# A change to a kernel

A Trainium2 kernel in raw Bass. Each change is traced through the code before it is run; then its result is given, and at the end why.

## The inputs

From the reference program:

~~~python
kernel_name = 'mk_seq_preln_d1_jaxref_r8_da3bb0'
~~~

The reference program's inputs, by name, type and shape:

~~~text
L0_attn_x: float32 [8, 512, 128]
L0_attn_Wq: float32 [128, 128]
L0_attn_bq: float32 [128]
L0_attn_Wk: float32 [128, 128]
L0_attn_bk: float32 [128]
L0_attn_Wv: float32 [128, 128]
L0_attn_bv: float32 [128]
L0_attn_Wo: float32 [128, 128]
L0_attn_bo: float32 [128]
L0_ffn_Wg_s: float32 [256, 128]
L0_ffn_Wu_s: float32 [256, 128]
L0_ffn_Wd_s: float32 [128, 256]
L0_ffn_Wg: float32 [8, 256, 128]
L0_ffn_Wu: float32 [8, 256, 128]
L0_ffn_Wd: float32 [8, 128, 256]
L0_ffn_Wr: float32 [8, 128]
L0_ffn_rb: float32 [8]
~~~

## The kernel

This version passes the check below. Parts that the changes do not touch are left out, as marked.

~~~python
from contextlib import ExitStack
import numpy as np
import concourse.bass as bass
from concourse import mybir
ALU = mybir.AluOpType
ACT = mybir.ActivationFunctionType
AX = mybir.AxisListType
F32 = mybir.dt.float32
F16 = mybir.dt.float16
U32 = mybir.dt.uint32
I32 = mybir.dt.int32
P = 128
ROWS, SEQ, DM = 8, 512, 128
HEADS, DK = 16, 8
GROUPS, PER = 4, 4
TT = SEQ // P
EXP, HID, CH = 9, 256, 2
ROUTED = EXP - 1
PAD = ROUTED + 6
EPS = 1e-5
GRID = 128.0
MAGIC_K, MAGIC_Q = 1.5 * 2.0 ** 15, 2.0 ** 15
KSCALE = 8.0
QSCALE = (GRID / KSCALE) * 30.0 / (np.sqrt(DK) * 2.0 * np.pi)
SIN_SCALE = -float(np.nextafter(np.float32(2.0 * np.pi / GRID), np.float32(0.0)))
PAIRS = HEADS // 2
SUM_ROW, BACK_ROW = 24, 25
def two_halves(hi, lo):
    bits = np.array([lo, hi], np.float16).view(np.float32)
    return float(bits[0])
TWO_MAGIC_Q = two_halves(MAGIC_Q, MAGIC_Q)
TWO_MAGIC_K = two_halves(MAGIC_K, MAGIC_K)
TWO_BACK_K = -two_halves(-MAGIC_K, -MAGIC_K)
XSCALE, WSCALE = 256.0, 64.0
HSCALE = 16.0
UNSCALE = 1.0 / (XSCALE * WSCALE)
DOWN_UNSCALE = 1.0 / (HSCALE * WSCALE)
WCOLS = 2 * HID + CH * DM
PIECES = WCOLS // P
GU_PIECES, D_PIECES = range(2 * CH), range(2 * CH, PIECES)
TO_WHOLE = 1.5 * 2.0 ** 23
SLOTS = 2 * GROUPS * TT
UNITS = SLOTS // 2
RING = 4
LAG = 4
LAST_SUMS = {0: 14, 2: 15}
TAIL = ROWS * SLOTS
TAIL_SUMS = {0: 14, 1: 15}
S_XT1, S_COPYX1, S_Q, S_SCALEQ, S_K, S_SCALEK, S_V = 1, 2, 3, 4, 8, 9, 11
S_QHI, S_QLO, S_KHI, S_KLO, S_PLACEV, S_KNEG = 5, 6, 10, 12, 13, 13
S_STOREQ, S_LOADQ, S_STOREK, S_LOADK = 7, 12, 14, 20
S_STATS1, S_AGGR1, S_POW1, S_APPLY1, S_ADDBO = 27, 28, 28, 29, 31
S_COPYO, S_OUT, S_RES, S_STATS2, S_AGGR2, S_POW2, S_APPLY2, S_XHI, S_XLO = 3, 6, 7, 8, 9, 9, 11, 14, 15
S_XT2, S_COPYX2, S_ROUTE, S_LOGIT, S_TANH, S_TOP, S_CHOOSE = 16, 17, 19, 20, 20, 21, 22
S_PREFIX, S_DISPATCH, S_SCATTER = 23, 24, 27
E_COPYO, E_OUT, E_RES, E_POW2, E_APPLY2, E_XHI, E_XLO = 1, 4, 5, 6, 8, 11, 13
E_XT2, E_COPYX2, E_ROUTE, E_LOGIT, E_TANH, E_TOP, E_CHOOSE = 16, 17, 20, 21, 21, 23, 25
E_TILES = 26
PLACE_AT = {1: 2, 3: 3, 9: 4, 11: 5, 17: 6, 19: 7}
FIRST_SHIFT = 2
DVE_COPIES = (0, 1, 2)
PREP_FIRST, PREP_EVERY = 12, 4
ROUTE_GROUPS = [(0, 1), (2, 3), (4, 5), (6,)]
DENSE = 7
GROUP_OF = {j: g for g, rows in enumerate(ROUTE_GROUPS) for j in rows}
GTILES = [2 * TT * len(rows) + ROUTED - 1 for rows in ROUTE_GROUPS]
MAXT = max(GTILES)
MAXN = TT * max(len(rows) for rows in ROUTE_GROUPS)
XT, GR, HR, HB, YR = 3, 2, 2, 4, 4
BATCH = 23
SETS = 3
def token_tile(g, j, t):
    return MAXN - TT * len(ROUTE_GROUPS[g]) + TT * ROUTE_GROUPS[g].index(j) + t
def scatter_slot(g, k):
    return SLOTS * (ROUTE_GROUPS[g][-1] + 1) + S_SCATTER + k + k // 2
SCATTERS = [2 * TT * len(rows) for rows in ROUTE_GROUPS]
SHARED, SPARSE, FULL = "shared", "sparse", "full"
def plan():
    shared = [(SLOTS * (j + 1) + S_COPYX2 + 3, (SHARED, j, t, None, 1)) for j in range(ROWS - 1) for t in range(TT)]
    sparse = [(scatter_slot(g, SCATTERS[g]) + 8, (SPARSE, g, i, None, 1)) for g in range(len(ROUTE_GROUPS)) for i in range(GTILES[g])]
    jobs, slots = [], []
    for a in range(SLOTS + 1, TAIL, 2):
        queue = sparse if sparse and sparse[0][0] <= a else shared
        if queue and queue[0][0] <= a:
            jobs.append(queue.pop(0)[1])
            slots.append(a)
    def in_twos(queue):
        out = []
        while queue:
            ready, (kind, row, t, e, _) = queue.pop(0)
            two = t % 2 == 0 and bool(queue) and queue[0][1][:3] == (kind, row, t + 1)
            if two:
                queue.pop(0)
            out.append((ready, (kind, row, t, e, 2 if two else 1)))
        return out
    sparse, late = in_twos(sparse), [job for _, job in in_twos(shared)]
    dense = [(SHARED, DENSE, t, None, 2) for t in range(0, TT, 2)] + [(FULL, DENSE, t, e, 2) for t in range(0, TT, 2) for e in range(ROUTED)]
    a = TAIL
    while sparse or late or dense:
        if sparse and sparse[0][0] <= a:
            jobs.append(sparse.pop(0)[1])
        elif late:
            jobs.append(late.pop(0))
        elif a >= TAIL + E_TILES and dense:
            jobs.append(dense.pop(0))
        else:
            a += 2
            continue
        slots.append(a)
        a += 2
    return jobs, slots
JOBS, GU_SLOT = plan()
NJ = len(JOBS)
GU_MAIN = sum(a < TAIL for a in GU_SLOT)
def down_slots():
    out = []
    for d, a in enumerate(GU_SLOT):
        if d < GU_MAIN and a + 6 >= TAIL:
            a = TAIL if a + 6 <= TAIL + 1 else out[-1] + 2
        else:
            a = a + 6
        out.append(max(a, out[-1]) if out else a)
    return out
D_SLOT = down_slots()
def down_homes():
    out = ["up"] * (GU_MAIN - 1) + ["gate"]
    for a in D_SLOT[GU_MAIN:]:
        out.append("r" if a >= TAIL + E_CHOOSE + 4 and out[-1] == "o" else "o")
    return out
D_HOME = down_homes()
ROUTED_JOBS = [d for d, job in enumerate(JOBS) if job[0] == SPARSE]
RANK = {d: r for r, d in enumerate(ROUTED_JOBS)}
LAST_JOB = {}
for _d, _job in enumerate(JOBS):
    LAST_JOB[_job[:2]] = _d
END = D_SLOT[-1] + 1
def batches():
    return [(g, a, min(a + BATCH, GTILES[g])) for g in range(len(ROUTE_GROUPS)) for a in range(0, GTILES[g], BATCH)]
BATCHES = batches()
LOADS = [(g, k, min(2, GTILES[g] - k)) for g in range(len(ROUTE_GROUPS)) for k in range(0, GTILES[g], 2)]
def load_of(d):
    _, g, t, _, _ = JOBS[d]
    return LOADS.index((g, t - t % 2, min(2, GTILES[g] - t + t % 2)))
LAST_OF_LOAD = {load_of(d): d for d in ROUTED_JOBS}
def row_slots():
    out = []
    for n, (g, _, _) in enumerate(LOADS):
        a = scatter_slot(g, SCATTERS[g]) + 1
        if n >= XT:
            a = max(a, GU_SLOT[LAST_OF_LOAD[n - XT]] + 1)
        out.append(max(a, out[-1]) if out else a)
    return out
ROW_SLOT = row_slots()
Y_SLOT = [D_SLOT[d] + 1 for d in ROUTED_JOBS]
LAST_RANK = [RANK[LAST_JOB[SPARSE, g]] for g in range(len(ROUTE_GROUPS))]
def gather_slots():
    taken = {scatter_slot(g, k) for g in range(len(ROUTE_GROUPS)) for k in range(SCATTERS[g])}
    out = []
    for g in range(len(ROUTE_GROUPS)):
        a, mine = Y_SLOT[LAST_RANK[g]] + 6, []
        while len(mine) < SCATTERS[g]:
            near = [a + d in taken for d in (-2, -1, 0, 1, 2)]
            if not (near[2] or near[0] and near[1] or near[1] and near[3] or near[3] and near[4]):
                mine.append(a)
                taken.add(a)
            a += 1
        out.append(mine)
    return out
GATHER_SLOT = gather_slots()
GATHERS_BEFORE = [sum(SCATTERS[:g]) for g in range(len(ROUTE_GROUPS))]
def combine_slot(g, row):
    last = GATHER_SLOT[g][2 * TT * (row + 1) - 1]
    if g == len(ROUTE_GROUPS) - 1:
        return last + 6
    return max(last + 8, TAIL + 16) if last + 8 >= TAIL else last + 8
END = max(END, combine_slot(len(ROUTE_GROUPS) - 1, 0) + TT + 3)
HI_ACT = [d for d in range(NJ) if d >= GU_MAIN]
_gathering = {a for slots in GATHER_SLOT for a in slots}
LO_DVE = [d for d in HI_ACT if GU_SLOT[d] + 2 in _gathering or GATHER_SLOT[-1][-1] <= GU_SLOT[d] <= GATHER_SLOT[-1][-1] + 3]
HI_DVE = [d for d in range(NJ) if d not in HI_ACT]
LO_POOL = [d for d in range(NJ) if d not in LO_DVE]
Y_ACT = [d for d in ROUTED_JOBS if D_SLOT[d] >= TAIL]
READ_DVE = [d for d in range(NJ) if d not in Y_ACT]
def at(slots):
    found = {}
    for i, a in enumerate(slots):
        found.setdefault(a, []).append(i)
    return found
GU_AT, D_AT = at(GU_SLOT), at(D_SLOT)
ROWS_AT, Y_AT = at(ROW_SLOT), at(Y_SLOT)
def first_use(g, first):
    return next(a for a, job in zip(GU_SLOT, JOBS) if job[:2] == (SPARSE, g) and job[2] + job[4] > first)
BATCH_AT = at([first_use(g, first) - 2 for g, first, _ in BATCHES])
TURNED = 6
for _j in range(ROWS - TURNED):
    assert GU_SLOT[LAST_JOB[SHARED, _j]] < SLOTS * (_j + TURNED + 1) + S_XT2
def scatters_at(a):
    return [(g, k // (2 * TT), k // 2 % TT, k % 2) for g in range(len(ROUTE_GROUPS))
            for k in range(SCATTERS[g]) if scatter_slot(g, k) == a]
def gathers_at(a):
    return [(g, k // (2 * TT), k // 2 % TT, k % 2) for g in range(len(ROUTE_GROUPS))
            for k, slot in enumerate(GATHER_SLOT[g]) if slot == a]
def combines_at(a):
    return [(g, row) for g, rows in enumerate(ROUTE_GROUPS) for row in range(len(rows)) if combine_slot(g, row) == a]
def combined_rows(g, row):
    return sum(len(rows) for rows in ROUTE_GROUPS[:g]) + row + 1
def prep_at(a):
    e, off = divmod(a - PREP_FIRST, PREP_EVERY)
    return e if 0 <= e < EXP and off == 0 else None
def sine_attention_moe_kernel(nc, x, wq, bq, wk, bk, wv, bv, wo, bo, wgu, wd, wr, rb, ident, out):
    with ExitStack() as ctx:
        def sb(name, shape, dt=F32):
            return ctx.enter_context(nc.sbuf_tensor(name, shape, dt))
        def ps(name, shape):
            return ctx.enter_context(nc.psum_tensor(name, shape, F32))
        def sem(name):
            return ctx.enter_context(nc.semaphore(name))
        def sems(name, n):
            return [sem(f"{name}{i}") for i in range(n)]
        def dram(name, shape, dt):
            return nc.dram_tensor(name, shape, dt, kind="Internal").ap()
        score = [ps(f"score{i}", [P, 2, SEQ]) for i in range(2)]
        tile_ps = ps("tile_ps", [P, 2, SEQ])
        o_ps, r_ps = (ps(n, [P, SEQ]) for n in ("o_ps", "r_ps"))
        sets = [tile_ps, score[0], score[1]]
        g_ps, d_ps = tile_ps[:, 0, :], tile_ps[:, 1, :]
        x_all = sb("x_all", [P, ROWS * TT * DM])
        keys = [sb(f"keys{i}", [P, PAIRS, SEQ], F16) for i in range(2)]
        queries = [sb(f"queries{i}", [P, PAIRS, SEQ], F16) for i in range(2)]
        magic, magic_sum, magic_back, two_back = (sb(n, [P, 1]) for n in ("magic", "magic_sum", "magic_back", "two_back"))
        vals = [sb(f"vals{i}", [P, TT, HEADS * 32]) for i in range(2)]
        attn = [sb(f"attn{i}", [P, PER, SEQ]) for i in range(RING)]
        wq_s, wk_s, wv_s, wo_s, id_s = (sb(n, [P, DM]) for n in ("wq_s", "wk_s", "wv_s", "wo_s", "id_s"))
        id16, upper, ones = (sb(n, [P, P], F16) for n in ("id16", "upper", "ones"))
        bv_s, bo_s = sb("bv_s", [P, DM]), sb("bo_s", [P, DM])
        bq_s, bk_s, bqs, bks = (sb(n, [P, 1]) for n in ("bq_s", "bk_s", "bqs", "bks"))
        wr_s, wr64, rb_s = sb("wr_s", [P, ROUTED]), sb("wr64", [P, ROUTED]), sb("rb_s", [P, ROUTED])
        wr_hi, wr_lo = sb("wr_hi", [P, ROUTED], F16), sb("wr_lo", [P, ROUTED], F16)
        stats = [sb(f"stats{i}", [P, TT, 6]) for i in range(2)]
        mv = [sb(f"mv{i}", [P, TT, 2]) for i in range(2)]
        var_eps = [sb(f"var_eps{i}", [P, TT]) for i in range(2)]
        rstd = [sb(f"rstd{i}", [P, TT]) for i in range(2)]
        minus_half = sb("minus_half", [P, TT])
        xn, xs = sb("xn", [P, TT, DM]), sb("xs", [P, TT, DM])
        xn_t = sb("xn_t", [P, SEQ])
        qf, kf = sb("qf", [P, SEQ]), sb("kf", [P, SEQ])
        q_parts, k_parts, k_minus = (sb(n, [P, 2, SEQ], F16) for n in ("q_parts", "k_parts", "k_minus"))
        o_t = sb("o_t", [P, SEQ])
        x_pack = [sb(f"x_pack{i}", [P, TT, 2 * DM], F16) for i in range(4)]
        x2_t = [sb(f"x2_t{i}", [P, 2 * SEQ], F16) for i in range(TURNED)]
        first_q, first_k = (x2_t[i][:, :].rearrange("p (h t) -> p h t", h=2) for i in range(2))
        put_q_hi, put_q_lo, put_k_hi, put_k_lo = (
            x_pack[i][:, :, :].rearrange("p t n -> p (t n)").rearrange("p (j m) -> p j m", j=PAIRS) for i in range(4))
        q_rest, k_rest = sb("q_rest", [P, 1]), sb("k_rest", [P, 1])
        w_hi, w_lo = ([sb(f"{n}{k}", [P, EXP, P], F16) for k in range(PIECES)] for n in ("w_hi", "w_lo"))
        xt = [sb(f"xt{i}", [P, 2, 2 * P], F16) for i in range(XT)]
        gate = [sb(f"gate{i}", [P, 2 * HID]) for i in range(GR)]
        hid = [sb(f"hid{i}", [P, 2 * HID]) for i in range(HR)]
# ... lines 259 to 274 left out
        before = sb("before", [P, ROUTED])
# ... lines 276 to 308 left out
        cleared, scattered, gathered = sem("cleared"), sem("scattered"), sems("gathered", 3)
        xt_loaded, y_stored = sems("xt_loaded", XT), sems("y_stored", YR)
        gu_done, gate_ready, hid_ready, hi_by_dve, hi_by_act, lo_by_pool, lo_by_dve, down_done, d_read, y_copied = (
            sem(n) for n in ("gu_done", "gate_ready", "hid_ready", "hi_by_dve", "hi_by_act", "lo_by_pool", "lo_by_dve", "down_done", "d_read", "y_copied"))
        half_summed, combined, out_stored = sem("half_summed"), sem("combined"), sem("out_stored")
        def x_row(b):
            return x_all[:, b * TT * DM:(b + 1) * TT * DM]
        def x_tile(b, t):
            return x_all[:, (b * TT + t) * DM:(b * TT + t + 1) * DM]
        block = ctx.enter_context(nc.Block())
        def in_chunks(half):
            return half.rearrange("p (c n) -> p c n", c=CH)
        def gu_banks(d):
            if d < GU_MAIN:
                return in_chunks(g_ps[:, 0:HID]), in_chunks(g_ps[:, HID:2 * HID])
            mine = sets[(d - GU_MAIN + 1) % SETS]
            n = JOBS[d][4]
            return tuple(in_chunks(mine[:, k, 0:n * HID]) for k in range(2))
        def first_ring(size):
            return (GU_MAIN % (2 * size) + 1) // 2
        def buffer_of(size, d):
            if d < GU_MAIN:
                return d % (2 * size) // 2
            return (d - GU_MAIN + first_ring(size)) % size
        def cells(ring, d):
            mine = ring[buffer_of(len(ring), d)]
            if d < GU_MAIN:
                return in_chunks(mine[:, d % 2 * HID:(d % 2 + 1) * HID])
            return in_chunks(mine[:, 0:JOBS[d][4] * HID])
        def last_in_cells(size, d):
            if d < GU_MAIN:
                return d - 2 * size if d >= 2 * size else None
            return max(i for i in range(d) if buffer_of(size, i) == buffer_of(size, d))
        def d_bank(d):
            home = {"up": d_ps, "gate": g_ps, "o": o_ps[:, :], "r": r_ps[:, :]}[D_HOME[d]]
            return home[:, 0:JOBS[d][4] * DM]
        def own(e):
            return ROUTED if e == 0 else e - 1
        def wait_hi(engine, d):
            if d in HI_ACT:
                engine.wait_ge(hi_by_act, HI_ACT.index(d) + 1)
            else:
                engine.wait_ge(hi_by_dve, HI_DVE.index(d) + 1)
        def wait_lo(engine, d):
            if d in LO_DVE:
                engine.wait_ge(lo_by_dve, LO_DVE.index(d) + 1)
            else:
                engine.wait_ge(lo_by_pool, LO_POOL.index(d) + 1)
        def wait_read(engine, d):
            if d in Y_ACT:
                engine.wait_ge(y_copied, Y_ACT.index(d) + 1)
            else:
                engine.wait_ge(d_read, READ_DVE.index(d) + 1)
        def back_rows(g, row):
            return 2 * MAXN if g == len(ROUTE_GROUPS) - 1 else row * 2 * TT
        def gathers_of(g, row):
            return gathered[2 if g == len(ROUTE_GROUPS) - 1 else row]
        def scattered_by(g):
            return 16 * (GATHERS_BEFORE[g] + SCATTERS[g])
        @block.sync
        def _(sync):
            x_tiles = x.rearrange("b (t p) d -> p b t d", p=P)
            out_rows = out.rearrange("b (t p) d -> p b t d", p=P)
            def load_x(b, loaded):
                sync.dma_start(x_row(b).rearrange("p (t d) -> p t d", t=TT), x_tiles[:, b]).then_inc(loaded, 16)
# ... lines 374 to 387 left out
            def load_heads(tile, three, four, pairs, loaded):
                for i in range(2):
                    for row, n, store in ((0, 3, three), (32, 4, four)):
                        heads = store.rearrange("(j i d) g t -> i (d g) j t", j=PAIRS, i=2)
                        row += 64 * i
                        sync.dma_start(tile[row:row + DK * n, pairs, :], heads[i][:, pairs, :]).then_inc(loaded, 16)
            def load_queries(n):
                sync.wait_ge(q_stored, 64 * n)
                if n == 1:
                    sync.wait_ge(magic_rows, 2)
                load_heads(queries[n % 2], q_three, q_four, slice(0, PAIRS), q_loaded)
            def load_keys(n):
                sync.wait_ge(k_stored, 64 * n)
                load_heads(keys[n % 2], k_three, k_four, slice(0, PAIRS), k_loaded)
# ... lines 402 to 408 left out
            def load_rows(n):
                g, tile, count = LOADS[n]
                sync.wait_ge(scattered, scattered_by(g))
                if n >= XT:
                    sync.wait_ge(gu_done, LAST_OF_LOAD[n - XT] + 1)
                sync.dma_start_transpose(xt[n % XT][:, :, 0:count * P],
                                         x_sorted[g % 2][tile * P:(tile + count) * P, :]).then_inc(xt_loaded[n % XT], 16)
            def clear(i):
                sync.wait_ge(zeroed, 1)
                sync.dma_start(x_sorted[i].rearrange("(t p) n -> p t n", p=P),
                               zeros[:, :].unsqueeze(1).broadcast_to([P, MAXT, 2 * DM])).then_inc(cleared, 16)
# ... lines 420 to 428 left out
            def store_row(j, count):
                sync.wait_ge(combined, count)
                sync.dma_start(out_rows[:, j], x_row(j).rearrange("p (t d) -> p t d", t=TT)).then_inc(out_stored, 16)
            def store_last(t):
                wait_read(sync, JOBS.index((FULL, DENSE, t, ROUTED - 1, 2)))
                sync.dma_start(out_rows[:, DENSE, t:t + 2], x_all[:, (DENSE * TT + t) * DM:(DENSE * TT + t + 2) * DM].rearrange("p (t d) -> p t d", t=2)).then_inc(out_stored, 16)
            load_x(0, ld_x0)
# ... lines 436 to 442 left out
            for a in range(END + 1):
# ... lines 444 to 455 left out
                if b + 1 < ROWS:
                    if ahead == S_STOREQ:
                        store_q(b + 1)
                    if ahead == S_LOADQ:
                        load_queries(b + 1)
                    if ahead == S_STOREK:
                        store_k(b + 1)
                    if ahead == S_LOADK:
                        load_keys(b + 1)
                e = prep_at(a - 3)
# ... lines 466 to 469 left out
                for t in range(0, TT, 2):
                    if D_SLOT[JOBS.index((FULL, DENSE, t, ROUTED - 1, 2))] == a:
                        store_last(t)
            sync.wait_ge(out_stored, 16 * (ROWS - 1 + TT // 2))
# ... lines 474 to 478 left out
        def _(pe):
# ... lines 480 to 490 left out
            def project_q(n, bank):
                pe.wait_ge(xt_ready, n + 1)
                pe.matmul(bank, wq_s[:, :], xn_t[:, :], start=True, stop=True).then_inc(q_done, 1)
            def project_k(n, bank):
                if n:
                    pe.wait_ge(qf_ready, n + 1)
                if n >= 2:
                    pe.wait_ge(x1_done, n - 1)
                pe.matmul(bank, wk_s[:, :], xn_t[:, :], start=True, stop=True).then_inc(k_done, 1)
# ... lines 500 to 569 left out
            def ranks(g):
                last = ROUTE_GROUPS[g][-1]
                t0 = token_tile(g, ROUTE_GROUPS[g][0], 0)
                picked = mask[g % 2]
                pe.wait_ge(mask_ready, last + 1)
                pe.wait_ge(logit_ready, last + 1)
                pe.matmul(r_ps[:, t0 * ROUTED:(MAXN + 1) * ROUTED], upper[:, :],
                          picked[:, t0:MAXN + 1, :].rearrange("p t e -> p (t e)"), start=True, stop=False, skip_group_check=True)
# ... lines 578 to 591 left out
            def piece(d, m, part):
                kind, row, t, e, _ = JOBS[d]
                if kind == SPARSE:
                    return part[:, :, :].rearrange("p e n -> p (e n)")[:, bass.ds(place_of[row, t + m], P)]
                return part[:, own(e + 1 if kind == FULL else 0), :]
# ... lines 597 to 606 left out
            def gate_up(d):
                kind, row, t, e, n = JOBS[d]
                if kind == SPARSE:
                    load = load_of(d)
                    first = t % 2 * P
                    pe.wait_ge(xt_loaded[load % XT], 16 * (load // XT + 1))
                    halves = [xt[load % XT][:, half, first:first + n * P] for half in range(2)]
                else:
                    pe.wait_ge(x2t_ready, row + 1)
# ... lines 616 to 645 left out
            def down(d):
# ... lines 647 to 654 left out
                if D_HOME[d] in D_HOME[:d]:
                    wait_read(pe, d - 1 - D_HOME[:d][::-1].index(D_HOME[d]))
                look_ahead(d, D_PIECES)
                his, los = cells(hid_hi, d), cells(hid_lo, d)
# ... lines 659 to 669 left out
            def put_heads(bank, hi_place, lo_place, pair, halves):
                pe.matmul(bank, hi_place[:, pair, :], halves[:, 0, :], start=True, stop=False)
                pe.matmul(bank, lo_place[:, pair, :], halves[:, 1, :], start=False, stop=True).then_inc(put_done, 1)
            def put_keys(pair, bank):
                put_heads(bank, put_k_hi, put_k_lo, pair, first_k)
            def put_queries(pair, bank):
                put_heads(bank, put_q_hi, put_q_lo, pair, first_q)
# ... lines 677 to 692 left out
            for a in range(END + 1):
# ... lines 694 to 722 left out
                if b + 1 < ROWS:
                    if ahead == S_XT1:
                        xt1(b + 1)
                    if ahead == S_Q:
                        project_q(b + 1, r_ps[:, :])
                    if ahead == S_K:
                        project_k(b + 1, r_ps[:, :])
                    if ahead == S_V:
                        project_v(b + 1, r_ps[:, :])
                if 1 <= b < ROWS:
                    if s == S_OUT:
                        project_out(b - 1)
                    if s == S_XT2:
                        xt2(b - 1)
                    if s == S_ROUTE:
                        route(b - 1)
                    if s == S_PREFIX and b - 1 in GROUP_OF and ROUTE_GROUPS[GROUP_OF[b - 1]][-1] == b - 1:
                        ranks(GROUP_OF[b - 1])
                if tail == E_XT2:
# ... lines 742 to 745 left out
        def _(act):
            def copy_xt(n):
                act.wait_ge(xt1_done, n + 1)
                if n:
                    act.wait_ge(v_done, n)
                act.activation(xn_t[:, :], r_ps[:, :], ACT.Copy).then_inc(xt_ready, 1)
            def scale_q(n, bank):
                act.wait_ge(q_done, n + 1)
                if n:
                    act.wait_ge(q_split, n)
                act.activation(qf[:, :], bank, ACT.Identity, bias=bqs[:, 0:1], scale=float(QSCALE)).then_inc(qf_ready, 1)
            def scale_k(n, bank):
                act.wait_ge(k_done, n + 1)
                if n:
                    act.wait_ge(k_split, n)
                act.activation(kf[:, :], bank, ACT.Identity, bias=bks[:, 0:1], scale=KSCALE).then_inc(kf_ready, 1)
# ... lines 762 to 768 left out
            def copy_o(j):
                act.wait_ge(summed, j * UNITS + UNITS)
                if j:
                    act.wait_ge(y_done, j)
                act.activation(o_t[:, :], o_ps[:, :], ACT.Copy).then_inc(o_ready, 1)
            def copy_x2(j):
                act.wait_ge(xt2_done, j + 1)
                act.activation(x2_t[j % TURNED][:, :], r_ps[:, :].bitcast(F16), ACT.Copy).then_inc(x2t_ready, 1)
            def tanh_half(j):
                act.wait_ge(logit_ready, j + 1)
                act.activation(tanh_z[:, :, :], logit[:, :, :], ACT.Tanh, scale=0.5).then_inc(tanh_ready, 1)
            def silu(d):
                act.wait_ge(gu_done, d + 1)
                if d >= GR:
                    act.wait_ge(hid_ready, d - GR + 1)
                act.activation(in_chunks(gate[d % GR][:, 0:JOBS[d][4] * HID]), gu_banks(d)[0], ACT.Silu, scale=UNSCALE).then_inc(gate_ready, 1)
            def hidden_hi(d):
                act.wait_ge(hid_ready, d + 1)
                act.wait_ge(down_done, last_in_cells(HB, d) + 1)
                act.activation(cells(hid_hi, d), cells(hid, d), ACT.Copy).then_inc(hi_by_act, 1)
            def copy_y(d):
                r, n = RANK[d], JOBS[d][4]
                act.wait_ge(down_done, d + 1)
                if r >= YR:
                    act.wait_ge(y_stored[r % YR], 16 * (r // YR))
                act.activation(y_sb[r % YR][:, 0:n * DM], d_bank(d), ACT.Copy).then_inc(y_copied, 1)
# ... lines 795 to 810 left out
            for a in range(END + 1):
# ... lines 812 to 824 left out
                if b + 1 < ROWS:
                    if ahead == S_COPYX1 and b not in DVE_COPIES:
                        copy_xt(b + 1)
                    if ahead == S_SCALEQ and b not in DVE_COPIES:
                        scale_q(b + 1, r_ps[:, :])
                    if ahead == S_SCALEK and b not in DVE_COPIES:
                        scale_k(b + 1, r_ps[:, :])
                if 1 <= b < ROWS:
                    if s == S_COPYO and b not in DVE_COPIES:
                        copy_o(b - 1)
                    if s == S_COPYX2 and b not in DVE_COPIES:
                        copy_x2(b - 1)
                    if s == S_TANH:
                        tanh_half(b - 1)
                if tail == E_COPYO:
# ... lines 840 to 845 left out
        def _(dve):
            def norm_stats(n, which):
                for t in range(TT):
                    ins = dve.bn_stats(stats[which][:, t, :], x_tile(n, t))
                ins.then_inc(stats_done[which], 1)
            def copy_xt(n):
                dve.wait_ge(xt1_done, n + 1)
                dve.wait_ge(v_done, n)
                dve.tensor_copy(xn_t[:, :], r_ps[:, :]).then_inc(xt_ready, 1)
            def scale_q(n):
                dve.wait_ge(q_done, n + 1)
                dve.wait_ge(q_split, n)
                dve.wait_ge(bias_ready, 2)
                dve.tensor_scalar(qf[:, :], r_ps[:, :], float(QSCALE), bqs[:, 0:1], ALU.mult, ALU.add).then_inc(qf_ready, 1)
            def scale_k(n):
                dve.wait_ge(k_done, n + 1)
                dve.wait_ge(k_split, n)
                dve.wait_ge(bias_ready, 2)
                dve.tensor_scalar(kf[:, :], r_ps[:, :], KSCALE, bks[:, 0:1], ALU.mult, ALU.add).then_inc(kf_ready, 1)
            def copy_o(j):
                dve.wait_ge(summed, j * UNITS + UNITS)
                if j:
                    dve.wait_ge(y_done, j)
                dve.tensor_copy(o_t[:, :], o_ps[:, :]).then_inc(o_ready, 1)
            def copy_x2(j):
                dve.wait_ge(xt2_done, j + 1)
                dve.tensor_copy(x2_t[j % TURNED][:, :], r_ps[:, :].bitcast(F16)).then_inc(x2t_ready, 1)
# ... lines 873 to 889 left out
            def norm_second(n, tiles):
                dve.wait_ge(rstd_ready[1], n + 1)
                for t in tiles:
                    ins = dve.tensor_scalar(xs[:, t, :], x_tile(n, t), mv[1][:, t, 0:1], rstd[1][:, t:t + 1], ALU.subtract, ALU.mult)
                ins.then_inc(xs_ready, 1)
# ... lines 895 to 903 left out
            def q_hi(n):
                dve.wait_ge(qf_ready, n + 1)
                if n >= 2:
                    dve.wait_ge(q_stored, 64 * (n - 1))
                halves = q_parts if n else first_q
                dve.tensor_copy(halves[:, 0, :], qf[:, :]).then_inc(q_hi_ready, 1)
            def q_lo(n):
                dve.wait_ge(q_hi_ready, n + 1)
                halves = q_parts if n else first_q
                dve.tensor_tensor(halves[:, 1, :], qf[:, :], halves[:, 0, :], ALU.subtract).then_inc(q_split, 1)
            def k_hi(n):
                dve.wait_ge(kf_ready, n + 1)
                if n >= 2:
                    dve.wait_ge(k_stored, 64 * (n - 1))
                halves = k_parts if n else first_k
                dve.tensor_copy(halves[:, 0, :], kf[:, :]).then_inc(k_hi_ready, 1)
            def k_lo(n):
                dve.wait_ge(k_hi_ready, n + 1)
                halves = k_parts if n else first_k
                dve.tensor_tensor(halves[:, 1, :], kf[:, :], halves[:, 0, :], ALU.subtract).then_inc(k_split, 1)
            def k_neg(n):
                dve.wait_ge(k_split, n + 1)
                dve.tensor_scalar(k_minus[:, :, :], k_parts[:, :, :], -1.0, None, ALU.mult).then_inc(k_negated, 1)
            def put(matrix, first, step, n, skip, sign):
                flat = matrix.rearrange("p j m -> p (j m)")
                dst = bass.AP(flat.tensor, flat.offset + first, [flat.ap[0], [64, HEADS], [step, DK], [skip, n]])
                src = id_s[:, :].rearrange("p (h d) -> p h d", d=DK).unsqueeze(3).broadcast_to([P, HEADS, DK, n])
                return dve.tensor_scalar(dst, src, sign, None, ALU.mult)
            def place_keys(pair, bank):
                dve.wait_ge(put_done, 1 + pair if pair < 2 else 2 * pair + 1)
                dve.tensor_scalar(keys[0][:, pair, :], bank, k_rest[:, 0:1], None, ALU.add).then_inc(k_placed, 1)
            def place_queries(pair, bank):
                dve.wait_ge(put_done, 2 * pair + 2)
                dve.tensor_scalar(queries[0][:, pair, :], bank, q_rest[:, 0:1], None, ALU.add).then_inc(q_placed, 1)
            def magic_queries(par):
                dve.memset(queries[par][:, :, :].rearrange("p h t -> p (h t)").bitcast(F32), TWO_MAGIC_Q).then_inc(magic_rows, 1)
            def magic_keys(par):
                dve.tensor_copy(keys[par][:, :, :].rearrange("p h t -> p (h t)").bitcast(F32),
                                magic[:, 0:1].broadcast_to([P, PAIRS * SEQ // 2])).then_inc(magic_rows, 1)
# ... lines 943 to 948 left out
            def residual(j):
                dve.wait_ge(y_done, j + 1)
                dve.wait_ge(res_ready, j + 1)
                dve.tensor_tensor(x_row(j), r_ps[:, :], x_row(j), ALU.add).then_inc(x1_done, 1)
                dve.wait_ge(x1_done, j + 1)
# ... lines 954 to 961 left out
            def pack_lo(j):
                dve.wait_ge(x_hi_ready, j + 1)
                mine = x_pack[j % 4]
                dve.tensor_tensor(mine[:, :, DM:2 * DM], xs[:, :, :], mine[:, :, 0:DM], ALU.subtract).then_inc(pack_ready, 1)
            def logits(j):
                dve.wait_ge(r_done, j + 1)
                bias = rb_s[:, :].unsqueeze(1).broadcast_to([P, TT, ROUTED])
                dve.scalar_tensor_tensor(out=logit[:, :, :], in0=r_ps[:, 0:TT * ROUTED].rearrange("p (t e) -> p t e", t=TT),
                                         scalar=UNSCALE, in1=bias, op0=ALU.mult, op1=ALU.add).then_inc(logit_ready, 1)
# ... lines 971 to 993 left out
            def settle(g, k):
                dve.wait_ge(place_step, 13 * g + k)
# ... lines 996 to 1013 left out
            def places(g):
                tiles = slice(token_tile(g, ROUTE_GROUPS[g][0], 0), MAXN)
                dve.wait_ge(pos_ready, g + 1)
                dve.scalar_tensor_tensor(out=chosen[:, tiles, :], in0=pos[:, tiles, :], scalar=1.0, in1=mask[g % 2][:, tiles, :],
                                         op0=ALU.add, op1=ALU.mult).then_inc(place_step, 1)
                settle(g, 8)
                dve.tensor_reduce(far[:, tiles], chosen[:, tiles, :], AX.X, ALU.max)
                dve.tensor_reduce(both[:, tiles], chosen[:, tiles, :], AX.X, ALU.add).then_inc(place_step, 1)
                settle(g, 9)
                dve.scalar_tensor_tensor(out=place[g][0][:, tiles], in0=both[:, tiles], scalar=-1.0, in1=far[:, tiles],
                                         op0=ALU.add, op1=ALU.subtract)
                dve.tensor_scalar(place[g][1][:, tiles], far[:, tiles], -1.0, None, ALU.add).then_inc(places_ready, 1)
            def tile_experts(g):
                nt = GTILES[g]
                ends = scan[3][0:1, ROUTED:].unsqueeze(1).broadcast_to([1, nt, ROUTED])
                dve.tensor_tensor(started[0:1, 0:nt, :], ends, tile_no[0:1, 0:nt].unsqueeze(2).broadcast_to([1, nt, ROUTED]), ALU.is_le).then_inc(place_step, 1)
                settle(g, 10)
                dve.tensor_reduce(passed[0:1, 0:nt], started[0:1, 0:nt, :], AX.X, ALU.add).then_inc(place_step, 1)
                settle(g, 11)
                dve.tensor_scalar(expert[g][0:1, 0:nt], passed[0:1, 0:nt], float(ROUTED - 1), float(P), ALU.min, ALU.mult).then_inc(experts_ready, 1)
            def shares(g):
                t0 = token_tile(g, ROUTE_GROUPS[g][0], 0)
                tiles, n = slice(t0, MAXN), MAXN - t0
                w = weight[g % 2][:, tiles, :]
                dve.tensor_tensor(is_far[:, tiles, :], chosen[:, tiles, :], far[:, tiles].unsqueeze(2).broadcast_to([P, n, ROUTED]), ALU.is_equal).then_inc(place_step, 1)
                settle(g, 12)
                dve.tensor_tensor(far_w[:, tiles, :], is_far[:, tiles, :], w, ALU.mult).then_inc(place_step, 1)
                settle(g, 13)
                dve.tensor_tensor(near_w[:, tiles, :], w, far_w[:, tiles, :], ALU.subtract).then_inc(shares_ready, 1)
                dve.tensor_reduce(share[g][1][:, tiles], far_w[:, tiles, :], AX.X, ALU.add)
                dve.wait_ge(shares_ready, 2 * g + 1)
                dve.tensor_reduce(share[g][0][:, tiles], near_w[:, tiles, :], AX.X, ALU.add).then_inc(shares_ready, 1)
            def hidden(d):
                dve.wait_ge(gate_ready, d + 1)
                before_it = last_in_cells(HR, d)
                if before_it is not None:
                    wait_lo(dve, before_it)
                dve.scalar_tensor_tensor(out=cells(hid, d), in0=gu_banks(d)[1], scalar=UNSCALE * HSCALE, in1=in_chunks(gate[d % GR][:, 0:JOBS[d][4] * HID]),
                                         op0=ALU.mult, op1=ALU.mult).then_inc(hid_ready, 1)
                if d in HI_ACT:
                    return
                dve.wait_ge(hid_ready, d + 1)
                before_it = last_in_cells(HB, d)
                if before_it is not None:
                    dve.wait_ge(down_done, before_it + 1)
                dve.tensor_copy(cells(hid_hi, d), cells(hid, d)).then_inc(hi_by_dve, 1)
            def hidden_lo(d):
                wait_hi(dve, d)
                dve.tensor_tensor(cells(hid_lo, d), cells(hid, d), cells(hid_hi, d), ALU.subtract).then_inc(lo_by_dve, 1)
            def read_down(d):
                kind, row, t, e, n = JOBS[d]
                dve.wait_ge(down_done, d + 1)
                here = d_bank(d)
                if kind == SPARSE:
                    r = RANK[d]
                    if r >= YR:
                        dve.wait_ge(y_stored[r % YR], 16 * (r // YR))
                    dve.tensor_copy(y_sb[r % YR][:, 0:n * DM], here).then_inc(d_read, 1)
                    return
                mine = x_all[:, (row * TT + t) * DM:(row * TT + t + n) * DM]
                if kind == SHARED:
                    dve.wait_ge(x1_done, row + 1)
                    dve.scalar_tensor_tensor(out=mine, in0=here, scalar=DOWN_UNSCALE, in1=mine, op0=ALU.mult, op1=ALU.add).then_inc(d_read, 1)
                    return
                dve.wait_ge(weight_ready, ROWS)
                wait_read(dve, JOBS.index((FULL, row, t, e - 1, 2) if e else (SHARED, row, t, None, 2)))
                for m in range(2):
                    ins = dve.scalar_tensor_tensor(out=x_tile(row, t + m), in0=here[:, m * DM:(m + 1) * DM], scalar=weight[len(ROUTE_GROUPS) % 2][:, t + m, e:e + 1],
                                                   in1=x_tile(row, t + m), op0=ALU.mult, op1=ALU.add)
                ins.then_inc(d_read, 1)
            def combine(g, row, t, c):
                j = ROUTE_GROUPS[g][row]
                if (t, c) == (0, 0):
                    dve.wait_ge(gathers_of(g, row), 16 * 2 * TT * (1 if g == len(ROUTE_GROUPS) - 1 else g + 1))
                    wait_read(dve, LAST_JOB[SHARED, j])
                    dve.wait_ge(shares_ready, 2 * g + 2)
                if c:
                    dve.wait_ge(half_summed, TT * (combined_rows(g, row) - 1) + t + 1)
                tile = token_tile(g, j, t)
                ins = dve.scalar_tensor_tensor(out=x_tile(j, t), in0=y_back[:, back_rows(g, row) + 2 * t + c, :], scalar=share[g][c][:, tile:tile + 1],
                                               in1=x_tile(j, t), op0=ALU.mult, op1=ALU.add)
                if c == 0:
                    ins.then_inc(half_summed, 1)
                elif t == TT - 1:
                    ins.then_inc(combined, 1)
            for matrix in (put_k_hi, put_k_lo, put_q_hi, put_q_lo):
                dve.memset(matrix.rearrange("p j m -> p (j m)").bitcast(F32), 0.0).then_inc(puts_clear, 1)
            dve.wait_ge(ld_x0, 16)
            norm_stats(0, 0)
            norm_aggr(0, 0)
            dve.wait_ge(ld_id, 16)
            dve.tensor_tensor(magic_sum[:, :], id_s[:, SUM_ROW:SUM_ROW + 1], id_s[:, 64 + SUM_ROW:64 + SUM_ROW + 1], ALU.add)
            dve.tensor_tensor(magic_back[:, :], id_s[:, BACK_ROW:BACK_ROW + 1], id_s[:, 64 + BACK_ROW:64 + BACK_ROW + 1], ALU.add).then_inc(magic_step, 1)
            dve.wait_ge(magic_step, 1)
            dve.tensor_tensor(q_rest[:, :], magic_sum[:, :], magic_back[:, :], ALU.add)
            dve.tensor_tensor(k_rest[:, :], magic_sum[:, :], magic_back[:, :], ALU.subtract)
            dve.tensor_scalar(two_back[:, :], magic_back[:, :], TWO_BACK_K, None, ALU.mult).then_inc(magic_step, 1)
            norm_first(0, (0, 1))
            norm_first(0, (2, 3))
            dve.wait_ge(magic_step, 2)
            dve.tensor_scalar(q_rest[:, :], q_rest[:, :], MAGIC_Q, None, ALU.mult)
            dve.tensor_scalar(k_rest[:, :], k_rest[:, :], MAGIC_K, None, ALU.mult)
            dve.scalar_tensor_tensor(out=magic[:, :], in0=magic_sum[:, :], scalar=TWO_MAGIC_K, in1=two_back[:, :],
                                     op0=ALU.mult, op1=ALU.subtract).then_inc(magic_step, 1)
            dve.wait_ge(puts_clear, 4)
            put(put_k_hi, 0, 3, 2, 2, 1.0)
            put(put_k_hi, 32, 4, 2, 2, -1.0)
            put(put_k_lo, 1, 3, 1, 1, 1.0)
            put(put_k_lo, 33, 4, 2, 2, -1.0)
            put(put_q_hi, 0, 3, 2, 1, 1.0)
            put(put_q_hi, 32, 4, 2, 1, 1.0)
            put(put_q_lo, 2, 3, 1, 1, 1.0)
            put(put_q_lo, 34, 4, 2, 1, 1.0).then_inc(puts_ready, 1)
            dve.wait_ge(magic_step, 3)
            k_hi(0)
            k_lo(0)
            q_hi(0)
            q_lo(0)
            place_keys(0, g_ps)
            place_keys(1, d_ps)
            dve.wait_ge(ld_small, 48)
            dve.wait_ge(consts, 1)
            place_v(0, score[1][:, 0, :])
            for a in range(END + 1):
                b, s = divmod(a, SLOTS)
                tail = a - TAIL
                ahead = s - FIRST_SHIFT if b == 0 else s
                for i in D_AT.get(a, ()):
                    if i in READ_DVE:
                        read_down(i)
                for i in GU_AT.get(a - 3, ()):
                    if i in LO_DVE:
                        hidden_lo(i)
                for i in GU_AT.get(a, ()) if b < ROWS else GU_AT.get(a - 1, ()):
                    if b < ROWS or i >= GU_MAIN:
                        hidden(i)
                if a in PLACE_AT:
                    place_keys(PLACE_AT[a], g_ps)
                    place_queries(PLACE_AT[a], d_ps)
                if a == 0:
                    dve.wait_ge(ld_x1, 16)
                    norm_stats(1, 0)
                    norm_aggr(1, 0)
                if a == 2:
                    norm_first(1, (0, 1))
                    norm_first(1, (2, 3))
                if a == 5:
                    magic_queries(1)
                if a == 7:
                    magic_keys(1)
                if b + 1 < ROWS:
                    if ahead == S_QHI:
                        q_hi(b + 1)
                    if ahead == S_QLO:
                        q_lo(b + 1)
                    if ahead == S_KHI:
                        k_hi(b + 1)
                    if ahead == S_PLACEV:
                        place_v(b + 1, r_ps[:, :])
                    if ahead == S_KLO:
                        k_lo(b + 1)
                    if ahead == S_KNEG:
                        k_neg(b + 1)
                if b in DVE_COPIES:
                    if ahead == S_COPYX1:
                        copy_xt(b + 1)
                    if ahead == S_SCALEQ:
                        scale_q(b + 1)
                    if ahead == S_SCALEK:
                        scale_k(b + 1)
                    if b and s == S_COPYO:
                        copy_o(b - 1)
                    if b and s == S_COPYX2:
                        copy_x2(b - 1)
                if b + 2 < ROWS:
                    if s == S_STATS1:
                        dve.wait_ge(ld_x, 16 * (b + 1))
                        norm_stats(b + 2, 0)
                    if s == S_AGGR1:
                        norm_aggr(b + 2, 0)
                    if s in (S_APPLY1, S_APPLY1 + 1):
                        norm_first(b + 2, (0, 1) if s == S_APPLY1 else (2, 3))
                if 1 <= b < ROWS:
                    j = b - 1
                    last = j in GROUP_OF and ROUTE_GROUPS[GROUP_OF[j]][-1] == j
                    if s == S_RES:
                        residual(j)
                    if s == S_STATS2:
                        norm_stats(j, 1)
                    if s == S_AGGR2:
                        norm_aggr(j, 1)
                    if s in (S_APPLY2, S_APPLY2 + 1):
                        norm_second(j, (0, 1) if s == S_APPLY2 else (2, 3))
                    if s == S_XHI:
                        pack_hi(j)
                    if s == S_XLO:
                        pack_lo(j)
                    if s == S_LOGIT:
                        logits(j)
                    if s == S_TOP:
                        top_two(j)
                    if s == S_CHOOSE:
                        choose(j)
                    if last and s == S_DISPATCH:
                        parts(GROUP_OF[j])
                    if last and s == S_DISPATCH + 1:
                        places(GROUP_OF[j])
                    if last and s == S_DISPATCH + 2:
                        tile_experts(GROUP_OF[j])
                    if last and s == S_DISPATCH + 7:
                        shares(GROUP_OF[j])
                if tail == E_RES:
                    residual(ROWS - 1)
                    norm_stats(ROWS - 1, 1)
                    norm_aggr(ROWS - 1, 1)
                if tail in (E_APPLY2, E_APPLY2 + 1):
                    norm_second(ROWS - 1, (0, 1) if tail == E_APPLY2 else (2, 3))
                if tail == E_XHI:
                    pack_hi(ROWS - 1)
                if tail == E_XLO:
                    pack_lo(ROWS - 1)
                if tail == E_LOGIT:
                    logits(ROWS - 1)
                if tail == E_TOP:
                    top_two(ROWS - 1)
                if tail == E_CHOOSE:
                    choose(ROWS - 1)
                e = prep_at(a - 2)
                if e is not None:
                    split_weights(e)
                for t in range(TT):
                    for g, row in combines_at(a - t):
                        combine(g, row, t, 0)
                    for g, row in combines_at(a - t - 1):
                        combine(g, row, t, 1)
        @block.gpsimd
        def _(pool):
            def inv_sqrt(n, which):
                pool.wait_ge(var_ready[which], n + 1)
                pool.tensor_tensor(rstd[which][:, :], var_eps[which][:, :], minus_half[:, :], ALU.pow).then_inc(rstd_ready[which], 1)
            def add_bo(n):
                pool.wait_ge(xn_ready, 2 * n + 2)
                row = x_row(n).rearrange("p (t d) -> p t d", t=TT)
                pool.tensor_tensor(row, row, bo_s[:, :].unsqueeze(1).broadcast_to([P, TT, DM]), ALU.add).then_inc(res_ready, 1)
            def weights_hi(e):
                pool.wait_ge(staged[e % 2], 32 * (e // 2 + 1))
                for k in range(PIECES):
                    ins = pool.tensor_scalar(w_hi[k][:, own(e), :], stage[e % 2][:, k * P:(k + 1) * P], WSCALE, 1.0, ALU.mult, ALU.mult)
                ins.then_inc(w_hi_ready, 1)
            def hidden_lo(d):
                wait_hi(pool, d)
                pool.tensor_tensor(cells(hid_lo, d), cells(hid, d), cells(hid_hi, d), ALU.subtract).then_inc(lo_by_pool, 1)
            def scatter(g, row, t, c):
                j = ROUTE_GROUPS[g][row]
                tile = token_tile(g, j, t)
                if (row, t, c) == (0, 0, 0):
                    pool.wait_ge(places_ready, g + 1)
                    pool.wait_ge(cleared, 32)
                pool.indirect_dma_start(out=x_sorted[g % 2], out_offset=bass.IndirectOffsetOnAxis(ap=place[g][c][:, tile:tile + 1], axis=0),
                                        in_=x_pack[j % 4][:, t, :], in_offset=None).then_inc(scattered, 16)
            def gather(g, row, t, c):
                j = ROUTE_GROUPS[g][row]
                tile = token_tile(g, j, t)
                if (row, t, c) == (0, 0, 0):
                    for i in range(YR):
                        pool.wait_ge(y_stored[i], 16 * len(range(i, LAST_RANK[g] + 1, YR)))
                if (t, c) == (0, 0) and 0 < g < len(ROUTE_GROUPS) - 1:
                    pool.wait_ge(combined, combined_rows(g - 1, row))
                pool.indirect_dma_start(out=y_back[:, back_rows(g, row) + 2 * t + c, :], out_offset=None, in_=y_sorted[g % 2],
                                        in_offset=bass.IndirectOffsetOnAxis(ap=place[g][c][:, tile:tile + 1], axis=0)).then_inc(gathers_of(g, row), 16)
            pool.memset(minus_half[:, :], -0.5)
            pool.memset(vals[0][:, :, :], 0.0)
            pool.memset(vals[1][:, :, :], 0.0).then_inc(consts, 1)
            pool.wait_ge(consts, 1)
            inv_sqrt(0, 0)
            pool.wait_ge(xn_ready, 2)
            pool.memset(wanted[:, :, :], -1.0)
            pool.memset(prob[:, :, :], -1.0)
            for i in range(2):
                pool.memset(mask[i][:, :, :], 0.0)
            for k in range(4):
                pool.memset(scan[k][:, :], 0.0)
            pool.memset(ones[:, :], 1.0)
            pool.memset(zeros[:, :], 0.0).then_inc(zeroed, 1)
            pool.iota(tile_no[:, :], [[1, MAXT]], base=0, channel_multiplier=0, allow_small_or_imprecise_dtypes=True)
            pool.iota(lane[:, :], [[1, P]], base=0, channel_multiplier=-1, allow_small_or_imprecise_dtypes=True).then_inc(lanes, 1)
            inv_sqrt(1, 0)
            pool.wait_ge(lanes, 1)
            pool.tensor_scalar(upper[:, :], lane[:, :], 0.0, 1.0, ALU.is_gt, ALU.mult)
            pool.wait_ge(ld_id, 16)
            pool.tensor_scalar(id16[:, :], id_s[:, :], 1.0, 1.0, ALU.mult, ALU.mult).then_inc(consts, 1)
            pool.wait_ge(ld_r, 16)
            pool.tensor_scalar(wr64[:, :], wr_s[:, :], WSCALE, 1.0, ALU.mult, ALU.mult).then_inc(table_step, 1)
            pool.wait_ge(table_step, 1)
            pool.tensor_scalar(wr_hi[:, :], wr64[:, :], 1.0, 1.0, ALU.mult, ALU.mult).then_inc(table_step, 1)
            pool.wait_ge(table_step, 2)
            pool.tensor_tensor(wr_lo[:, :], wr64[:, :], wr_hi[:, :], ALU.subtract).then_inc(consts, 1)
            pool.wait_ge(ld_small, 48)
            add_bo(0)
            add_bo(1)
            for a in range(END + 1):
                b, s = divmod(a, SLOTS)
                for i in GU_AT.get(a, ()) if b < ROWS else GU_AT.get(a - 2, ()):
                    if i in LO_POOL and (b < ROWS or i >= GU_MAIN):
                        hidden_lo(i)
                if 1 <= b < ROWS and s == S_POW2:
                    inv_sqrt(b - 1, 1)
                if a - TAIL == E_POW2:
                    inv_sqrt(ROWS - 1, 1)
                if b + 2 < ROWS:
                    if s == S_POW1:
                        inv_sqrt(b + 2, 0)
                    if s == S_ADDBO:
                        add_bo(b + 2)
                e = prep_at(a)
                if e is not None:
                    weights_hi(e)
                for which in scatters_at(a):
                    scatter(*which)
                for which in gathers_at(a):
                    gather(*which)
def kernel(L0_attn_x, L0_attn_Wq, L0_attn_bq, L0_attn_Wk, L0_attn_bk, L0_attn_Wv, L0_attn_bv, L0_attn_Wo, L0_attn_bo,
           L0_ffn_Wg_s, L0_ffn_Wu_s, L0_ffn_Wd_s, L0_ffn_Wg, L0_ffn_Wu, L0_ffn_Wd, L0_ffn_Wr, L0_ffn_rb):
    import concourse.bacc as _bacc
    from concourse.bass_utils import run_bass_kernel_spmd as _run
    order = np.arange(DM).reshape(PER, GROUPS, DK).transpose(1, 0, 2).reshape(-1)
    gate = np.concatenate([np.asarray(L0_ffn_Wg_s)[None], np.asarray(L0_ffn_Wg)]).transpose(0, 2, 1)
    up = np.concatenate([np.asarray(L0_ffn_Wu_s)[None], np.asarray(L0_ffn_Wu)]).transpose(0, 2, 1)
    down = np.concatenate([np.asarray(L0_ffn_Wd_s)[None], np.asarray(L0_ffn_Wd)]).transpose(0, 2, 1)
    arrays = {
        "x": np.asarray(L0_attn_x),
        "wq": np.asarray(L0_attn_Wq)[order].T, "bq": np.asarray(L0_attn_bq)[order].reshape(DM, 1),
        "wk": np.asarray(L0_attn_Wk)[order].T, "bk": np.asarray(L0_attn_bk)[order].reshape(DM, 1),
        "wv": np.asarray(L0_attn_Wv).T, "bv": np.asarray(L0_attn_bv),
        "wo": np.asarray(L0_attn_Wo).T, "bo": np.asarray(L0_attn_bo),
        "wgu": np.concatenate([gate, up], axis=2), "wd": down,
        "wr": np.asarray(L0_ffn_Wr).T, "rb": np.asarray(L0_ffn_rb),
        "ident": np.eye(P, dtype=np.float32),
    }
    nc = _bacc.Bacc("TRN2", target_bir_lowering=False, num_devices=1)
    arrays = {f"in_{n}": np.ascontiguousarray(a) for n, a in arrays.items()}
    args = [nc.dram_tensor(n, a.shape, mybir.dt.from_np(a.dtype), kind="ExternalInput").ap() for n, a in arrays.items()]
    out = nc.dram_tensor("out", (ROWS, SEQ, DM), F32, kind="ExternalOutput").ap()
    sine_attention_moe_kernel(nc, *args, out)
    return _run(nc, [arrays], core_ids=[0]).results[0]["out"]
~~~

## The check

Each version is built for the chip and then run in the instruction-level simulator with its race detector on. The run must end, and the outputs must be finite and agree with the reference within bounds. A version can fail by a data race, a semaphore race, a deadlock, NaN or inf, wrong values, a read of memory that it has not written, or a refusal by the build. The simulator fills memory that was never written with NaN and refuses most reads of bytes that still belong to an earlier tile. The race detector takes semaphore waits and drains, with what follows from them, as order. Queue order serves between TensorE's matmuls and transposes, except in the row-tile case below; on another engine it does not order a compute instruction's write after an earlier compute instruction's read, whatever the distance. It also counts as data races, when nothing orders them, two engines on one PSUM bank and 32-partition quadrant, reads included; two matmuls from different row tiles of one tiling mode into one bank and quadrant; and two Pool instructions in which different Q7 cores both read or both write the same 16 partitions, the cores being counted from each operand's start partition. A wait on an engine's compute instruction covers its earlier compute instructions. Most reads of SBUF or PSUM bytes last written under another tensor's name are refused, padding included.

## Change 1, to the kernel above

~~~diff
--- before.py
+++ after.py
@@ -46,13 +46,13 @@
 LAST_SUMS = {0: 14, 2: 15}
 TAIL = ROWS * SLOTS
 TAIL_SUMS = {0: 14, 1: 15}
-S_XT1, S_COPYX1, S_Q, S_SCALEQ, S_K, S_SCALEK, S_V = 1, 2, 3, 4, 8, 9, 11
-S_QHI, S_QLO, S_KHI, S_KLO, S_PLACEV, S_KNEG = 5, 6, 10, 12, 13, 13
-S_STOREQ, S_LOADQ, S_STOREK, S_LOADK = 7, 12, 14, 20
+S_XT1, S_COPYX1, S_Q, S_SCALEQ, S_K, S_SCALEK, S_V = 1, 2, 3, 4, 9, 10, 11
+S_QHI, S_QLO, S_KHI, S_KLO, S_PLACEV, S_KNEG = 5, 6, 11, 12, 13, 14
+S_STOREQ, S_LOADQ, S_STOREK, S_LOADK = 7, 12, 15, 20
 S_STATS1, S_AGGR1, S_POW1, S_APPLY1, S_ADDBO = 27, 28, 28, 29, 31
 S_COPYO, S_OUT, S_RES, S_STATS2, S_AGGR2, S_POW2, S_APPLY2, S_XHI, S_XLO = 3, 6, 7, 8, 9, 9, 11, 14, 15
-S_XT2, S_COPYX2, S_ROUTE, S_LOGIT, S_TANH, S_TOP, S_CHOOSE = 16, 17, 19, 20, 20, 21, 22
-S_PREFIX, S_DISPATCH, S_SCATTER = 23, 24, 27
+S_XT2, S_COPYX2, S_ROUTE, S_LOGIT, S_TANH, S_TOP, S_CHOOSE = 17, 18, 20, 21, 21, 22, 23
+S_PREFIX, S_DISPATCH, S_SCATTER = 25, 26, 28
 E_COPYO, E_OUT, E_RES, E_POW2, E_APPLY2, E_XHI, E_XLO = 1, 4, 5, 6, 8, 11, 13
 E_XT2, E_COPYX2, E_ROUTE, E_LOGIT, E_TANH, E_TOP, E_CHOOSE = 16, 17, 20, 21, 21, 23, 25
 E_TILES = 26
@@ -1220,7 +1220,7 @@
                         places(GROUP_OF[j])
                     if last and s == S_DISPATCH + 2:
                         tile_experts(GROUP_OF[j])
-                    if last and s == S_DISPATCH + 7:
+                    if last and s == S_DISPATCH + 5:
                         shares(GROUP_OF[j])
                 if tail == E_RES:
                     residual(ROWS - 1)
@@ -1269,6 +1269,9 @@
                 if (row, t, c) == (0, 0, 0):
                     pool.wait_ge(places_ready, g + 1)
                     pool.wait_ge(cleared, 32)
+                    if g:
+                        n = LOADS.index((g - 1, 0, 2))
+                        pool.wait_ge(xt_loaded[n % XT], 16 * (n // XT + 1))
                 pool.indirect_dma_start(out=x_sorted[g % 2], out_offset=bass.IndirectOffsetOnAxis(ap=place[g][c][:, tile:tile + 1], axis=0),
                                         in_=x_pack[j % 4][:, t, :], in_offset=None).then_inc(scattered, 16)
             def gather(g, row, t, c):
~~~

### Trace

1. The diff, hunk by hunk.
- K projection slots: S_K 8→9, S_SCALEK 9→10, S_KHI 10→11, S_KNEG 13→14, S_STOREK 14→15. Touches `r_ps`, `kf`, `k_parts`, `k_minus`.
- Router slots: S_XT2..S_CHOOSE each one later; S_PREFIX 23→25, S_DISPATCH 24→26, S_SCATTER 27→28. Touches `r_ps`, `x2_t`, `logit`, `mask`, and through `plan()` the job, load, gather and combine tables.
- `shares` at S_DISPATCH + 5 instead of + 7.
- Pool `scatter`: for g > 0 a wait on `xt_loaded[n % XT]` for load (g-1, 0, 2).

2. K chain. Does any consumer come ahead of its producer on an in-order queue? For b = 1 DVE does both: `scale_k(b + 1)` at 10, `k_hi` at 11, `k_lo` 12, `place_v` 13, `k_neg` 14. `scale_k` waits `k_done`, from PE slot 9. For b ≥ 3 ACT does the scaling at 10. In b = 0 everything shifts by 2 (K at 11, scale 12, khi 13). `store_k` at 15 is left out, but its slot follows `k_neg`. Each wait names a producer at an earlier slot, so this orders without a cycle.

3. `r_ps` users per row in the new order: xt1 1, copy 2, Q 3, scale 4, OUT 6, RES 7, K 9, scale 10, V 11, place 13, XT2 17, copy 18, ROUTE 20, LOGIT 21, PREFIX 25, DISPATCH 26. The sequence of users is unchanged. `project_k` waits `x1_done` ≥ n-1: with n = b+1 that is residual b-1, the last reader. `project_v`, `xt2`, `route` and `xt1` have waits that are left out; with the sequence kept, their predecessors stay the same. `ranks` prints `mask_ready` and `logit_ready` ≥ last+1, which covers the logits read. No bank conflict appears from the printed lines.

4. `shares`: old 24+7 = 31, new 26+5 = 31, the same slot. Place steps run parts (26), places (27; steps 8, 9), tile_experts (28; 10, 11), shares (31; 12, 13), so `settle` counts stay in order. `weight[0]` of group 2 is read at slot 223, while row 7's `choose` comes at 281. Nothing moves across.

5. Job plan by hand. GTILES = 23, 23, 23, 15. Shared rows 0..2 occupy 53..59, 85..91, 117..123. Group 0 scatters at 64+28 = 92..114 and is ready at 92+24+8 = 124, so its jobs take 125..169. Row 3 takes 171..177, row 4 181..187; group 1 (scatters 156..178, ready 188) takes 189..233; row 5 235..241; row 6 245..251; group 2 (scatters 220..242, ready 252) takes 253 and 255. GU_MAIN = 28+23+23+2 = 76.
In the old numbering group 2 was ready at 251, giving 27 shared + 46 + 3 = 76 as well, over the same slots. Ring parity therefore stays the same.

6. Does anything break because job 73 is now SHARED row 6 tile 3? Its D_SLOT: 251+6 = 257 ≤ TAIL+1, so 256; jobs 74 and 75 get 258 and 260. It is not in `ROUTED_JOBS`, hence in READ_DVE, and DVE reads it at slot 256; `wait_read` picks `d_read`. `y_copied` then begins with job 74. Row 6's `combine` waits `wait_read(dve, LAST_JOB[SHARED, j])`. Consistent.

7. Tail. Group 2 leaves tiles 2..22: ten pairs starting on even t and one single, slots 256..276. Pairs match LOADS entries such as (2, 2, 2), with `first = 0`. Group 3 is ready at 252+12+8 = 272, and its eight jobs take 278..292. Dense follows from 294. `late` is empty, so NJ is 113. D_HOME is "o" until slot 285 and then alternates. The TURNED assert: 59 < 32·7+17 = 241, and 91 < 273. Holds.

8. New wait values. LOADS counts are 12, 12, 12, 8, so n = 0, 12, 24, each n % 3 = 0, thresholds 16, 80, 144. Load n carries n//3 earlier increments of 16 on that semaphore: right counts. Can another increment meet the wait? Load n+3 is issued only after `gu_done` of load n's last job, and PE waited there for the same value; 144 is reached only by load 24. No ambiguity, the full multiple of 16 being the completion the Trainium skill's DMA page demands.

9. Deadlock through the new wait? Load 0 is at slot 115, Pool waits at 156. Load 12: max(179, load 9's last job at 163, +1) = 179, Pool at 220. Load 24: max(245, load 21's last job at 189+38 = 227, +1) = 245, Pool at 252. Load 24 waits `scattered` ≥ 16·48, and all those scatters are issued by Pool at 220..242, ahead of its wait. PE up to 227 needs Pool work only from earlier slots. Sync's earlier waits refer to work of earlier slots. No cycle.

10. Does the wait, or anything else, protect `x_sorted[g % 2]` from being overwritten while loads read it? Group 2 overwrites what loads 0..11 read. Load 12's `gu_done` wait proves only loads up to 9 consumed, and DMA issue order is not completion order, as the Trainium skill's DMA page states. Other path: `pool.wait_ge(places_ready, g + 1)`. `places(2)` runs on DVE at 219, after `hidden(d)` for the job at 169, which waits `gate_ready`, which follows `silu`'s `gu_done`, which follows PE's `xt_loaded` wait on load 11. A wait on a DVE instruction covers its earlier ones. For g = 3, `places` at 251 follows group 1's last job at 233. Both close.

11. Scatter sources. `x_pack[j % 4]` for row 4 is written at slot 174, while row 0's scatters end by 114; row 6 at 238 against group 1's 156..178. `pack_hi` is left out, but the margins remain large. `place[g]` is per group and `places_ready` is at 27 before scatter at 28.

12. Gathers. Group 0 starts at 176+6 = 182 and has no scatter nearby. Group 1 starts at 240+6 = 246: slots 246, 247, 249, 250, then blocked by scatters 252..262, resuming at 264. Its first gather waits stores of jobs with Y_SLOT ≤ 240, earlier than 246. Row 0 ends at 268, combine 276; row 1 at 280, combine 288. Group 2 starts at 283+6 = 289 and fills pairs to 311; its first waits `combined` ≥ 3, from 276 plus five slots, and its second half ≥ 4. Group 3 finds no room until about 313, so its combine comes after group 2's row at 319. The `half_summed` counts keep row order, and `gathered` thresholds 128, 256, 384 match eight gathers per row and group.

13. PE lookups: `BATCH_AT` for group 2 is 251, after `tile_experts(2)` at 220; group 3 is 276, after 252. `look_up` is left out, but expert values precede it.

14. Weighing. The riskiest new access is Pool's scatter of group 2 or 3 into a reused `x_sorted`, together with its added wait; `places_ready` through DVE's `hidden` orders the reads, and the load slots 179 and 245 precede 220 and 252. The rest is a regular shift with counts that come out. What remains is unseen waits on `r_ps` and tail tables. The forecast is a pass.

Verdict before the run: it passes the check (chance of passing: 83 in 100).

### Result

The version passed the check. It also gave the right result on a Trainium2 chip.

## Why change 1 passed

A near version failed with a semaphore race:

~~~text
SemaphoreRace: Pool (I-11733) increments semaphore 176:scattered from 768 to 784 and is not ordered after SP (I-409)'s wait for it >= 768, which can be met by Pool (I-11634) (incremented it to 528), Pool (I-11639) (incremented it to 544), Pool (I-11644) (incremented it to 560), Pool (I-11647) (incremented it to 576), Pool (I-11652) (incremented it to 592), Pool (I-11657) (incremented it to 608), Pool (I-11662) (incremented it to 624), Pool (I-11665) (incremented it to 640), Pool (I-11670) (incremented it to 656), Pool (I-11677) (incremented it to 672), Pool (I-11682) (incremented it to 688), Pool (I-11685) (incremented it to 704), Pool (I-11690) (incremented it to 720), Pool (I-11695) (incre [cut]
~~~

From that version to this one:

~~~diff
--- before.py
+++ after.py
@@ -1270,4 +1270,7 @@
                     pool.wait_ge(places_ready, g + 1)
                     pool.wait_ge(cleared, 32)
+                    if g:
+                        n = LOADS.index((g - 1, 0, 2))
+                        pool.wait_ge(xt_loaded[n % XT], 16 * (n // XT + 1))
                 pool.indirect_dma_start(out=x_sorted[g % 2], out_offset=bass.IndirectOffsetOnAxis(ap=place[g][c][:, tile:tile + 1], axis=0),
                                         in_=x_pack[j % 4][:, t, :], in_offset=None).then_inc(scattered, 16)
~~~

The place most easily broken is SP's `sync.wait_ge(scattered, scattered_by(g))` in `load_rows`. All groups share one `scattered`: for group 2 the value is 16·48 = 768, and group 3's first scatter raises it to 784. That is the pair the message names. The rule behind the message: an increment that a wait does not count must be ordered after that wait, or after the increments that the wait counts. The DMA skill page gives the harm: with DMAs in flight on one semaphore, a later one's partial increments can fill an earlier one's count.

The kernel before the change had group 2 ready at 243 + 8 = 251. Its first sparse job sat at 251, the slot of group 3's first scatter. Pool runs `hidden_lo(i)` before `scatter(*which)`, and `hidden_lo` follows DVE, ACT and PE back to `xt_loaded` of load 24, which SP issues after its wait.

With the new constants that job moves to 253 and the scatter to 252, so this chain no longer precedes the scatter.

`pool.wait_ge(xt_loaded[n % XT], 16 * (n // XT + 1))` replaces it. For g = 3, n = 24, Pool waits for 144 on `xt_loaded[0]`, which only load 24's completion reaches, after SP's wait.

The trace in hindsight. Right outcome, but the deciding hazard was not asked about. Step 9 came closest, placing load 24 at 245 and Pool's wait at 252, but looked only for a cycle. Step 8 asked "Can another increment meet the wait?" of `xt_loaded` only, not of `scattered`. Step 5 counted three sparse jobs before TAIL in the old plan and two in the new, but drew only ring parity from it.

False numbers: step 9, "Load 0 is at slot 115": 64 + 28 + 24 + 1 = 117. Step 9, "max(179, ...) = 179": 128 + 28 + 24 + 1 = 181, and step 14 repeats 179. Both still precede 156 and 220. Step 9 also puts all 48 scatters at 220..242: only group 2's sixteen run there, the other 32 at 92..114 and 156..178, which is earlier still.

Steps 2, 3, 11 and 13 leaned on left-out lines; the pass settles those doubts for this run.

To carry over. When slot constants move jobs relative to DMAs that share one counting semaphore across groups, check that the next group's first increment is ordered after the earlier group's wait, or after the increments which that wait counts, by a semaphore chain, not by slot numbers.
